# A change to a kernel

A Trainium2 kernel in Tile. Each change is traced through the code before it is run; then its result is given, and at the end why.

## The inputs

From the reference program:

~~~python
kernel_name = 'mk_hybrid_d2_jaxref_r8_e64ec9'
~~~

The reference program's inputs, by name, type and shape:

~~~text
L0_attn_a_hidden_states: float32 [4, 1024, 128]
L0_attn_a_Wq: float32 [128, 128]
L0_attn_a_Wf: float32 [128, 128]
L0_attn_a_Wi: float32 [128, 128]
L0_attn_a_Wo: float32 [128, 128]
L0_attn_b_Wq: float32 [128, 128]
L0_attn_b_Wk: float32 [128, 128]
L0_attn_b_Wv: float32 [128, 1024]
L0_attn_b_Wo: float32 [1024, 128]
L0_ffn_gate_weight: float32 [8, 128]
L0_ffn_ln_gamma: float32 [128]
L0_ffn_ln_beta: float32 [128]
L0_ffn_wi: float32 [8, 128, 512]
L0_ffn_wo: float32 [8, 512, 128]
L0_ffn_conf_w1: float32 [64, 128]
L0_ffn_conf_b1: float32 [64]
L0_ffn_conf_w2: float32 [1, 64]
L0_ffn_conf_b2: float32 [1]
L0_ffn_comp_w: float32 [1, 128]
L0_ffn_comp_b: float32 [1]
L1_attn_a_Wq: float32 [128, 128]
L1_attn_a_bq: float32 [128]
L1_attn_a_Wk: float32 [128, 128]
L1_attn_a_bk: float32 [128]
L1_attn_a_Wv: float32 [128, 128]
L1_attn_a_bv: float32 [128]
L1_attn_a_Wo: float32 [128, 128]
L1_attn_a_bo: float32 [128]
L1_attn_b_W_attn: float32 [128, 384]
L1_attn_b_b_attn: float32 [384]
L1_attn_b_W_proj: float32 [128, 128]
L1_attn_b_b_proj: float32 [128]
L1_attn_b_temperature: float32 [1]
L1_ffn_w1_w: float32 [512, 128]
L1_ffn_w1_s: float32 [512]
L1_ffn_w2_w: float32 [512, 128]
L1_ffn_w2_s: float32 [512]
L1_ffn_h1_w: float32 [512, 512]
L1_ffn_h1_s: float32 [512]
L1_ffn_h2_w: float32 [512, 512]
L1_ffn_h2_s: float32 [512]
L1_ffn_w3_w: float32 [128, 512]
L1_ffn_w3_s: float32 [128]
~~~

## The kernel

This version passes the check below. Parts that the changes do not touch are left out, as marked.

~~~python
import math
from collections import deque
from contextlib import ExitStack, contextmanager
from functools import partial
import numpy as np
import concourse.bass as bass
import concourse.tile as tile
from concourse import mybir
from concourse._compat import with_exitstack
from concourse.masks import make_identity
F32 = mybir.dt.float32
I32 = mybir.dt.int32
# ... lines 13 to 16 left out
P = 128
B, T = 4, 1024
NB = T // P
NT = B * NB
H = 16
# ... lines 22 to 27 stand in the diff
BIG = 1e30
class Core:
    def __init__(self, ctx: ExitStack, tc: tile.TileContext):
        self.tc, self.nc = tc, tc.nc
        nc = tc.nc
        self.const = ctx.enter_context(tc.tile_pool(name="const", bufs=1))
        self.x = self.const.tile([P, NT, P], F32, name="x")
        self.ident = self.const.tile([P, P], F32, name="ident")
        make_identity(nc, self.ident)
        self.ones = self.const.tile([P, P], F32, name="ones")
        nc.gpsimd.memset(self.ones, 1.0)
        self.turn = 0
    @contextmanager
    def psum(self, name, singles, doubles):
        space = bass.MemoryType.PSUM
        with (
            self.tc.tile_pool(name=f"{name}_ps1", bufs=singles, space=space) as self.ps1,
            self.tc.tile_pool(name=f"{name}_ps2", bufs=doubles, space=space) as self.ps2,
        ):
            yield
# ... lines 48 to 51 left out
    def evacuate(self, out, in_):
        self.turn += 1
        if self.turn % 2:
            self.nc.scalar.copy(out, in_)
        else:
            self.nc.vector.tensor_copy(out, in_)
    def transpose(self, dst, srcs, scale=None):
        for i in range(0, len(srcs), 4):
            part = srcs[i : i + 4]
            ps = self.bank()
            for j, src in enumerate(part):
                self.nc.tensor.transpose(ps[:, j * P : (j + 1) * P], src, self.ident)
            n = len(part) * P
            if scale is None:
                self.evacuate(dst[:, i * P : i * P + n], ps[:, :n])
            else:
                self.nc.scalar.activation(dst[:, i * P : i * P + n], ps[:, :n], AF.Copy, scale=scale)
# ... lines 69 to 96 left out
    def normed(self, pool, b, bufs=2):
# ... lines 98 to 102 left out
    def load(self, pool, name, ap, engine=None):
        t = pool.tile(list(ap.shape), F32, tag=name, name=name)
        (engine or self.nc.sync).dma_start(t, ap)
        return t
    def add_to_x(self, t, ps):
        self.nc.vector.tensor_add(self.x[:, t, :], self.x[:, t, :], ps)
def gated_linear_attention(k: Core, wqf_d, wi_d, wo_rep_d, x_d, prepare, after):
    nc, tc = k.nc, k.tc
    scale = DK ** (-0.5)
    with tc.tile_pool(name="gla_w", bufs=1) as wp, tc.tile_pool(name="gla", bufs=2) as pool:
# ... lines 113 to 129 left out
        ready = {}
# ... lines 131 to 170 left out
        def values(b, j):
            v = k.banks()
            for c in range(2):
                nc.tensor.matmul(
                    v[:, c * 512 : (c + 1) * 512],
                    lhsT=wi_rep[:, j, :],
                    rhs=ready[b][0][:, c * 512 : (c + 1) * 512],
                    start=True,
                    stop=True,
                )
            return v
        columns = [(b, j) for b in range(B) for j in range(DK)]
        following = iter(())
        for _ in front(0):
# ... lines 185 to 187 left out
        for n in range(len(columns) + 2):
            if n < len(columns):
                b, j = columns[n]
                _, qT, aT, kT = ready[b]
# ... lines 192 to 198 left out
                if j == 0:
                    ahead = front(b + 1) if b + 1 < B else iter(())
                next(ahead, None)
                if j == DK - 1:
                    next(ahead, None)
                if n + 1 < len(columns):
                    coming = values(*columns[n + 1])
                s = pool.tile([P, T], F32, tag="s", name="s", bufs=4)
                nc.vector.tensor_tensor_scan(s, aT, u, 0.0, ALU.mult, ALU.add)
                nc.gpsimd.tensor_mul(s, qT, s)
                seen[n] = s
                for _ in range(3):
                    next(following, None)
            if n >= 2:
# ... lines 213 to 216 left out
                for t in range(NB):
                    cut = slice(t * P, (t + 1) * P)
                    nc.tensor.matmul(
                        out[b][:, cut], lhsT=s[:, cut], rhs=wo_rep[:, j, :], start=(j == 0 and t % 4 == 0),
                        stop=(j == DK - 1), skip_group_check=True,
                    )
                if j == DK - 1:
                    rows = k.x[:, b * NB : (b + 1) * NB, :].rearrange("p t d -> p (t d)")
                    nc.vector.tensor_add(rows, rows, out.pop(b))
                    for _ in following:
                        pass
                    following = after(pool, b)
# ... lines 229 to 235 stand in the diff
        self.beta = k.load(pool, "beta", beta_d)
        self.wi_d, self.wo_d = wi_d, wo_d
        self.less = pool.tile([P, NE], F32, name="less")
        nc.gpsimd.iota(
            self.less, [[1, NE]], base=-NE, channel_multiplier=0, allow_small_or_imprecise_dtypes=True
        )
        self.spare = pool.tile([P, NT], F32, name="spare")
        nc.gpsimd.iota(
            self.spare, [[P, NT]], base=NSLOT, channel_multiplier=1, allow_small_or_imprecise_dtypes=True
        )
        self.before = pool.tile([P, P], F32, name="before")
        nc.gpsimd.affine_select(
            out=self.before, in_=k.ones, pattern=[[1, P]], compare_op=ALU.is_ge, fill=0.0,
            base=-1, channel_multiplier=-1,
        )
        self.carry = pool.tile([P, NE, NB], F32, name="carry")
# ... lines 252 to 266 stand in the diff
                k.load(pool, f"wi{e}", self.wi_d[e]),
                k.load(pool, f"wo{e}", self.wo_d[e].rearrange("(c p) h -> p c h", p=P)),
            )
            for e in range(NE)
        ]
def dispatch(k: Core, m: Experts, pool, name, b, tags):
    nc = k.nc
# ... lines 274 to 279 stand in the diff
        nc.vector.memset(m.taken, 0.0)
        m.sent.clear()
    mv = tile_of("mv", [P, NB, 2])
    for t in range(NB):
# ... lines 284 to 286 left out
    yield
    var = mv[:, :, 1]
    ve = tile_of("ve", [P, 2, NB])
    r = tile_of("r", [P, 2, NB])
    c = tile_of("c", [P, 2, NB])
# ... lines 292 to 299 left out
    nc.vector.tensor_scalar(c, c, -0.5, 1.5, ALU.mult, ALU.add)
    nc.vector.tensor_mul(r, r, c)
    nc.vector.tensor_mul(r[:, 1], r[:, 1], r[:, 0])
    shift = tile_of("shift", [P, 2, NB])
    for i in range(2):
# ... lines 305 to 322 stand in the diff
    for t in range(NB):
        nc.tensor.matmul(
            lg_ps[:, t * NE : (t + 1) * NE], lhsT=zT[:, t * P : (t + 1) * P], rhs=m.gateT,
            start=True, stop=True,
        )
    lg = tile_of("lg", shape)
    nc.vector.tensor_copy(lg, lg_ps[:, : NB * NE].rearrange("p (t e) -> p t e", e=NE))
    top = tile_of("top")
    nc.vector.tensor_reduce(top, lg, AX.X, ALU.max)
    top_b = top.unsqueeze(2).to_broadcast(shape)
    less_b = m.less.unsqueeze(1).to_broadcast(shape)
    onehot = tile_of("onehot", shape)
    nc.vector.tensor_tensor(onehot, lg, top_b, ALU.is_equal)
    nc.vector.tensor_mul(onehot, onehot, less_b)
    who = tile_of("who")
    nc.vector.tensor_reduce(who, onehot, AX.X, ALU.min)
    nc.vector.tensor_tensor(onehot, less_b, who.unsqueeze(2).to_broadcast(shape), ALU.is_equal)
    nc.vector.tensor_tensor(lg, lg, top_b, ALU.subtract)
    nc.scalar.activation(lg, lg, AF.Exp)
    yield
    flat = onehot.rearrange("p t e -> p (t e)")
    ps = k.bank()
    n = NB * NE
    nc.tensor.matmul(ps[:, :n], lhsT=m.before, rhs=flat, start=True, stop=True)
    nc.tensor.matmul(ps[:, n : 2 * n], lhsT=k.ones, rhs=flat, start=True, stop=True)
# ... lines 348 to 354 stand in the diff
    nc.vector.tensor_sub(counts[:, 0], counts[:, 0], counts[:, 1])
    nc.vector.tensor_add(counts[:, 1, :, 0], counts[:, 1, :, 0], m.taken)
    nc.vector.tensor_tensor_scan(
        ranks.rearrange("p e t -> p (e t)"), m.carry.rearrange("p e t -> p (e t)"),
        counts[:, 1].rearrange("p e t -> p (e t)"), 0.0, ALU.mult, ALU.add,
    )
    nc.vector.tensor_copy(m.taken, ranks[:, :, NB - 1])
    yield
    nc.vector.tensor_add(ranks, ranks, counts[:, 0])
    nc.vector.tensor_mul(ranks, ranks, onehot.rearrange("p t e -> p e t"))
    rank = tile_of("rank")
# ... lines 366 to 372 stand in the diff
    to = tile_of("to")
    nc.vector.tensor_add(to, base, rank)
    nc.vector.tensor_sub(to, to, spare)
    nc.vector.tensor_mul(to, to, keep)
# ... lines 377 to 389 stand in the diff
        )
        k.tc.declare_no_dep(sent.ins, group=f"sent_{name}", reason="rows of their own")
        m.sent.append(sent.ins.name)
# ... lines 393 to 417 stand in the diff
    def inner(e, givenT):
        hps = k.banks()
        for c in range(NI // P):
            nc.tensor.matmul(
                hps[:, c * CAP : (c + 1) * CAP], lhsT=weights[e][0][:, c * P : (c + 1) * P], rhs=givenT,
                start=True, stop=True,
            )
        hid = pool.tile([P, NI // P, CAP], F32, tag="hid", name="hid")
        nc.scalar.activation(hid.rearrange("p c s -> p (c s)"), hps, AF.Gelu)
        return hid
    def outer(e, hid):
        ops = k.bank()
        for a in range(CAP // P):
            for c in range(NI // P):
                nc.tensor.matmul(
# ... lines 433 to 443 stand in the diff
        if e + 2 < NE:
            ready.append(turned(e + 2))
# ... lines 446 to 465 stand in the diff
        self.by_head = near > 1
        self.q = [pool.tile([P, T], F32R, name=f"{name}_q{i}") for i in range(held)]
# ... lines 468 to 476 stand in the diff
            for t in tiles:
                clear = clears.memset(t.bitcast(F32), value)
                for before in behind:
                    k.tc.add_manual_dep(
                        clear.ins, before,
                        mybir.DependencyInfo(mybir.DependencyClass.Sync, mybir.DependencyReason.DATA),
                    )
        with ExitStack() as stack:
            tmp = scratch or stack.enter_context(k.tc.tile_pool(name=f"{name}_set", bufs=1))
            full = tmp.tile([P, 2, P], F32, name="full")
            nc.gpsimd.memset(full, 0.0)
            nc.gpsimd.tensor_copy(full[:, 0, :], k.ident)
            nc.gpsimd.affine_select(
                out=full[:, 1, :], in_=full[:, 1, :], pattern=[[1, P]], compare_op=ALU.is_ge,
                fill=-BIG, base=0, channel_multiplier=-1,
            )
            low = tmp.tile([P, 2, P], F32R, name="low")
            nc.gpsimd.tensor_copy(low, full)
            for g in range(2):
                for a in range(2):
                    loads.dma_start(
# ... lines 498 to 501 left out
        nc.gpsimd.affine_select(
            out=self.mask, in_=self.mask, pattern=[[-1, 512]], compare_op=ALU.is_ge, fill=-BIG,
            base=512 - P, channel_multiplier=1,
        )
    def lay_out(self, b, which, hi, lo):
        rows = self.images[b % 2][which][:, self.at :, :].rearrange("h (d a) t -> h d a t", a=4)
        for a in range(4):
            part = (lo if a >= 2 else hi) if which == 0 else (lo if a % 2 else hi)
            self.k.nc.sync.dma_start(rows[:, :, a, :], part.bitcast(F32))
    def load(self, n):
        b, p = divmod(n, H // 2)
        for which, tiles in ((0, self.q), (1, self.k_)):
            skip = self.at if which or not self.by_head else 0
            for g in range(2):
                self.k.nc.sync.dma_start(
                    tiles[n % self.held].bitcast(F32)[64 * g + skip : 64 * g + self.at + 4 * DK, :],
                    self.images[b % 2][which][2 * p + g, skip:, :],
                )
    def product(self, out, n, g, queries, keys, stationary, last, stop=True):
        rows = slice(64 * g, 64 * g + self.rows + 2 * last)
# ... lines 522 to 525 left out
    def hide(self, ps, g):
        for a in range(2):
            part = self.halves[64 * g : 64 * g + 64, a]
# ... lines 529 to 532 left out
    def maxima(self, n, pool, steps):
        k, nc = self.k, self.k.nc
        nm = pool.tile([P, 2, 2, NB], F32, tag="nm", name="nm", bufs=3)
        for i, c in steps:
            cols = min(512, (i + 1) * P - 512 * c)
            for g in range(2):
# ... lines 539 to 543 left out
                to = nm[:, c, g, i : i + 1]
# ... lines 545 to 590 left out
        for _ in range(min(n, len(later))):
# ... lines 592 to 596 left out
    for _ in range(len(BY_QUERY) * 3):
        next(ahead, None)
    late = None
# ... lines 600 to 632 left out
    for part in late:
# ... lines 634 to 638 left out
def causal_attention(k: Core, pairs: Pairs, wq_d, wk_d, wv_d, wo_d, after):
# ... lines 640 to 642 left out
    with (
        tc.tile_pool(name="ca", bufs=1) as one,
        tc.tile_pool(name="ca_s", bufs=2) as two,
        tc.tile_pool(name="ca_e", bufs=4) as work,
        tc.tile_pool(name="ca_ps", bufs=4, space=space) as k.ps1,
        tc.tile_pool(name="ca_pse", bufs=1, space=space) as ps_e,
        tc.tile_pool(name="ca_pso", bufs=1, space=space) as ps_o,
    ):
# ... lines 651 to 655 left out
        def prologue(b):
            xnT = k.normed(two, b, 1)
            normal[b] = xnT
            for which, w in enumerate((wq, wk)):
                hi = two.tile([P, T], F32R, tag="hi", name="hi", bufs=1)
                lo = two.tile([P, T], F32R, tag="lo", name="lo", bufs=1)
                for c in range(2):
                    cut = slice(c * 512, (c + 1) * 512)
# ... lines 664 to 671 left out
        held = {}
        def values(b, r):
            v = two.tile([P, NB, 4, dv], F32, tag="v", name="v")
            held[b, r] = v
            def piece(t):
                ps = k.bank()
                for i in range(2):
                    nc.tensor.matmul(
                        ps[:, i * 256 : (i + 1) * 256],
                        lhsT=normal[b][:, (t + i) * P : (t + i + 1) * P],
                        rhs=wv[:, r * 256 : (r + 1) * 256],
                        start=True, stop=True,
                    )
                nc.scalar.copy(v[:, t : t + 2].rearrange("p t h d -> p (t h d)"), ps)
            return [partial(piece, t) for t in range(0, NB, 2)]
        def project(b, r, c, ctxt):
            acc = held["acc", c]
# ... lines 689 to 695 left out
        def add(b, c):
            ps = k.bank()
            for t in range(4):
                cut = slice(t * P, (t + 1) * P)
                nc.tensor.transpose(ps[:, cut], held["acc", c][:, cut], k.ident)
            at = b * NB + 4 * c
            rows = k.x[:, at : at + 4, :].rearrange("p t d -> p (t d)")
            nc.vector.tensor_add(rows, rows, ps)
# ... lines 704 to 710 stand in the diff
                held["o"] = [ps_o.tile([P, 512], F32, tag=f"o{i}", name=f"o{i}") for i in range(2)]
                held["e"] = es
                if r == 0:
                    held["acc", c] = two.tile([P, 512], F32, tag=f"acc{c}", name=f"acc{c}", bufs=1)
            outs, v = held["o"], held[b, r]
            total = held["e"]
# ... lines 717 to 719 left out
            def product(which):
                for i in range(4):
                    nc.tensor.matmul(
                        outs[which][32 * i : 32 * i + 32, skip:],
                        lhsT=v[:, j, i, 32 * which : 32 * which + 32],
# ... lines 725 to 727 left out
            def first():
                product(0)
                if end:
                    nc.scalar.copy(raw[:, 0, :], outs[0])
            def second():
                product(1)
                if j:
                    for i in range(2):
                        to = total[i][:, :, skip:]
                        nc.gpsimd.tensor_add(to, to, es[i][:, :, : 512 - skip])
                if c == 0 and j == 0:
                    nb, nr = divmod(b * 4 + r + 1, 4)
                    if nb < B:
                        return values(nb, nr)
                if not end:
                    return
                nc.scalar.copy(raw[:, 1, :], outs[1])
                def sums():
# ... lines 746 to 751 left out
                    nc.scalar.copy(raw[:, 2, :], ps)
                def invert(t):
                    part = raw[:, 2, t * P : (t + 1) * P]
                    nc.vector.reciprocal(part, part)
                ctxt = two.tile([P, 2, 512], F32, tag="ctx", name="ctx")
# ... lines 757 to 760 left out
                todo.append(partial(project, b, r, c, ctxt))
                if r == 3:
                    todo.append(partial(add, b, c))
                    if c:
                        todo.append(partial(follow, b))
                return todo
            return first, second
        softmax_attention(
# ... lines 769 to 795 stand in the diff
        self.wk = k.load(pool, "aa_wk", wk_d)
        self.wv = k.load(pool, "aa_wv", wv_d)
        self.bq = k.load(pool, "aa_bq", bq_d)
        self.bk = k.load(pool, "aa_bk", bk_d)
        self.bv = k.load(pool, "aa_bv", bv_d)
        self.wo = k.load(pool, "aa_wo", wo_d)
        self.bo = k.load(pool, "aa_bo", bo_d)
        self.scale = k.load(pool, "aa_scale", temp_d.partition_broadcast(P))
def alibi_attention(k: Core, pairs: Pairs, weights: AlibiWeights):
    nc, tc = k.nc, k.tc
    space = bass.MemoryType.PSUM
    with (
        tc.tile_pool(name="aa", bufs=1) as one,
        tc.tile_pool(name="aa_s", bufs=2) as two,
        tc.tile_pool(name="aa_e", bufs=4) as work,
        tc.tile_pool(name="aa_ps", bufs=3, space=space) as k.ps1,
        tc.tile_pool(name="aa_pse", bufs=2, space=space) as ps_e,
        tc.tile_pool(name="aa_pso", bufs=1, space=space) as ps_o,
    ):
        wq, wk, wv, wo = weights.wq, weights.wk, weights.wv, weights.wo
        bq, bk, bv, bo, scale = weights.bq, weights.bk, weights.bv, weights.bo, weights.scale
        nc.vector.reciprocal(scale, scale)
        nc.vector.tensor_scalar_mul(scale, scale, 1.0 / math.sqrt(DK))
        ps = k.bank()
        nc.tensor.matmul(ps[:1, :P], lhsT=bv, rhs=wo, start=True, stop=True)
        nc.vector.tensor_add(bo, bo, ps[:1, :P])
        vs = [one.tile([P, NB, H, 32], F32, name=f"v{i}") for i in range(2)]
        def clear(v):
            nc.gpsimd.memset(v[:, :, :, DK:], 0.0)
            nc.gpsimd.memset(v[:, :, :, DK : DK + 1], 1.0)
        def prologue(b):
            xnT = k.normed(two, b, 1)
            for which, (w, bias) in enumerate(((wq, bq), (wk, bk))):
                hi = two.tile([P, T], F32R, tag="hi", name="hi", bufs=1)
                lo = two.tile([P, T], F32R, tag="lo", name="lo", bufs=1)
                for c in range(2):
                    cut = slice(c * 512, (c + 1) * 512)
# ... lines 833 to 855 left out
        held = {}
        def consume(b, r, c, j, es):
            skip = max(j - 4 * c, 0) * P
            end = j == 4 * c + 3
            if j == 0:
                held["o"] = ps_o.tile([P, 512], F32, tag="o", name="o")
                if r == 0:
                    held["ctx", c] = two.tile([P, 4, H, DK], F32, tag="ctx", name="ctx")
# ... lines 864 to 866 left out
            def second():
# ... lines 868 to 877 left out
                def divide():
                    ps = k.bank()
                    for i in range(4):
                        cut = slice(i * P, (i + 1) * P)
                        nc.tensor.transpose(ps[:, cut], o_sb[:, cut], k.ident)
                    got = ps.rearrange("p (t h d) -> p t h d", t=4, d=32)
                    sums = two.tile([P, 4, 4], F32, tag="sums", name="sums")
                    nc.vector.reciprocal(sums, got[:, :, :, DK])
                    nc.vector.tensor_mul(
                        ctxt[:, :, 4 * r : 4 * r + 4, :],
                        got[:, :, :, :DK],
                        sums.unsqueeze(3).to_broadcast([P, 4, 4, DK]),
# ... lines 890 to 893 left out
                def project():
# ... lines 895 to 900 left out
                    rows = k.x[:, at : at + 4, :].rearrange("p t d -> p (t d)")
                    nc.vector.tensor_add(rows, rows, ps)
# ... lines 903 to 905 left out
        softmax_attention(
            k, pairs, work, ps_e, 1.0, partial(pairs.maxima, pool=two, steps=BY_QUERY), prologue, consume,
            False, deque(),
        )
class Rotary:
    def __init__(self, k: Core, pool, wq_d, bq_d, wqs_d, bqs_d, wkkv_d, bkkv_d, wo_d, bo_d, cosT_d, sinT_d, cos_d, sin_d, block_d):
        self.k = k
        self.wq = k.load(pool, "ra_wq", wq_d)
        self.wqs = k.load(pool, "ra_wqs", wqs_d)
        self.wkkv = k.load(pool, "ra_wkkv", wkkv_d)
        self.bq = k.load(pool, "ra_bq", bq_d)
        self.bqs = k.load(pool, "ra_bqs", bqs_d)
# ... lines 918 to 928 stand in the diff
        xn = pool.tile([P, NB, P], F32, tag="ra_xn", name="ra_xn", bufs=1)
        for i in range(0, NB, 4):
            k.layernorm(pool, xn[:, i : i + 4, :], x[:, i : i + 4, :], 4)
            yield
        nc.gpsimd.tensor_add(x, x, self.bo.to_broadcast([P, NB, P]))
        xnT = pool.tile([P, T], F32, tag="ra_xnT", name="ra_xnT", bufs=1)
        k.transpose(xnT, [xn[:, t, :] for t in range(NB)])
        yield
        qT = pool.tile([P, T], F32, tag="ra_qT", name="ra_qT", bufs=1)
        for c in range(2):
            cut = slice(c * 512, (c + 1) * 512)
            ps = k.banks()
            for i, w in enumerate((self.wq, self.wqs)):
                nc.tensor.matmul(
                    ps[:, i * 512 : (i + 1) * 512], lhsT=w, rhs=xnT[:, cut], start=True, stop=True
                )
            other = pool.tile([P, 512], F32, tag="ra_other", name="ra_other", bufs=1)
            nc.vector.scalar_tensor_tensor(
                qT[:, cut], ps[:, :512], self.bq, self.cosT[:, cut], ALU.add, ALU.mult
            )
            nc.vector.scalar_tensor_tensor(
                other, ps[:, 512:], self.bqs, self.sinT[:, cut], ALU.add, ALU.mult
            )
            nc.gpsimd.tensor_add(qT[:, cut], qT[:, cut], other)
            yield
        kk = pool.tile([P, NB, P], F32, tag="ra_kk", name="ra_kk", bufs=1)
        v = pool.tile([P, NB, P], F32, tag="ra_v", name="ra_v", bufs=1)
        for t in range(NB):
# ... lines 957 to 962 left out
            for to, at, table in ((kk[:, t, :], 0, self.cos), (ks, P, self.sin)):
                nc.vector.tensor_mul(
                    to.rearrange("p (h d) -> p h d", d=DK),
                    ps[:, at : at + P].rearrange("p (h d) -> p h d", d=DK),
                    table[:, t, :].unsqueeze(1).to_broadcast([P, H, DK]),
                )
            nc.scalar.copy(v[:, t, :], ps[:, 2 * P : 3 * P])
            nc.gpsimd.tensor_add(kk[:, t, :], kk[:, t, :], ks)
            if t % 4 == 3:
                yield
        ps = k.bank()
# ... lines 974 to 978 left out
        nc.vector.tensor_mul(vk, ps[:, :P], self.block)
        yield
        ps = k.bank()
# ... lines 982 to 984 left out
        yield
        for i in range(0, NB, 4):
# ... lines 987 to 989 left out
                    ps[:, t * P : (t + 1) * P], lhsT=qT[:, (i + t) * P : (i + t + 1) * P], rhs=kvo,
                    start=True, stop=True,
                )
            rows = x[:, i : i + 4, :].rearrange("p t d -> p (t d)")
# ... lines 994 to 1018 stand in the diff
        ps = k.bank()
        nc.tensor.transpose(ps[:1, :P], each, k.ident)
        some = pool.tile([1, 1], F32, name="ff_some", bufs=1)
        nc.vector.tensor_reduce(some, ps[:1, :P], AX.X, ALU.max)
# ... lines 1023 to 1040 stand in the diff
            for name, ap in self.weights_d.items()
        }
def dense_layer(k: Core, f: Dense, name, before=None, out_d=None):
    flag = k.nc.values_load(f.inexact[0:1, 0:1], min_val=0, max_val=1)
    with k.tc.If(flag == 0) as whole:
        dense_parts(k, f, name, True, before, out_d)
    with whole.Else():
        dense_parts(k, f, name, False, before, out_d)
def dense_parts(k: Core, f: Dense, name, exact, before, out_d):
# ... lines 1050 to 1053 left out
    with tc.tile_pool(name=f"ff_{name}{n_parts}", bufs=2) as pool, tc.tile_pool(name=f"ff_{name}{n_parts}w", bufs=1) as wp:
        w = f.short if exact else f.load(k, wp)
        def parts(tag, shape, bufs):
            return [
                pool.tile(shape, kind, tag=f"{tag}{i}", name=f"{tag}{i}", bufs=bufs) for i in range(n_parts)
            ]
        normal = {}
        def norm(b):
            xn = pool.tile([P, NB, P], F32, tag="xn", name="xn", bufs=1)
            for i in range(0, NB, 4):
                k.layernorm(pool, xn[:, i : i + 4, :], k.x[:, b * NB + i : b * NB + i + 4, :], 4)
                yield
            to = parts("xnT", [P, T], 1)
            for i in range(0, NB, 4):
                ps = k.bank()
                for j in range(4):
                    nc.tensor.transpose(ps[:, j * P : (j + 1) * P], xn[:, i + j, :], k.ident)
# ... lines 1071 to 1073 left out
        def split(to, value, pool_does=False):
# ... lines 1075 to 1086 left out
        def lot(n):
# ... lines 1088 to 1092 left out
            cut = slice(half * 512, (half + 1) * 512)
            h = parts("h", [P, nc_h, 512], 3)
            for o in range(nc_h):
# ... lines 1096 to 1104 left out
                to = gate if exact else h[0][:, o, :]
# ... lines 1106 to 1141 left out
            rows = k.x[:, at : at + 4, :]
            nc.vector.tensor_add(
                rows.rearrange("p t d -> p (t d)"), rows.rearrange("p t d -> p (t d)"), ps
            )
            if out_d is not None:
                nc.sync.dma_start(
                    out_d[b, cut, :].rearrange("(t p) d -> p t d", p=P), rows
                )
            yield
        def all_before():
            for b in range(B):
                yield from before(pool, b)
        ahead = all_before() if before else iter(())
        for _ in range(16):
            next(ahead, None)
        lots = [lot(n) for n in range(2 * B)]
        for tick in range(5 * B + 2):
            for lane in range(2):
                n, stage = divmod(tick - 2 * lane, 5)
                if 0 <= n < B:
                    next(lots[2 * n + lane])
                next(ahead, None)
@with_exitstack
def kernel_body(ctx: ExitStack, tc: tile.TileContext, a: dict, out: bass.AP):
    k = Core(ctx, tc)
    dram = ctx.enter_context(tc.tile_pool(name="dram", bufs=1, space=bass.MemoryType.DRAM))
    wp = ctx.enter_context(tc.tile_pool(name="moe_w", bufs=1))
    if True:
# ... lines 1170 to 1183 stand in the diff
            gated_linear_attention(
# ... lines 1185 to 1220 stand in the diff
    "ra_wq", "ra_bq", "ra_wqs", "ra_bqs", "ra_wkkv", "ra_bkkv", "ra_wo", "ra_bo",
    "ra_cosT", "ra_sinT", "ra_cos", "ra_sin", "ra_block",
]
_ALIBI = [
    "aa_wq", "aa_wk", "aa_wv", "aa_bq", "aa_bk", "aa_bv", "aa_wo", "aa_bo", "aa_temp",
]
def _split(v):
    v = np.asarray(v, np.float32)
    hi = ((v.view(np.uint32) + np.uint32(0x800)) & np.uint32(0xFFFFF000)).view(np.float32)
    return hi, (v - hi).astype(np.float32)
def _alibi_rows():
    start = 2.0 ** (-(2.0 ** (-(math.log2(H) - 3))))
    slopes = np.float32([start * start**i for i in range(H)])
    tile_of, place = np.divmod(np.arange(T), P)
    q = np.zeros((H, NEAR, T), np.float32)
    kk = np.zeros((NEAR, T), np.float32)
    steps = P * (np.arange(NB)[:, None] - tile_of[None, :])
    q[:, :NB], q[:, NB : 2 * NB] = _split(slopes[:, None, None] * steps.astype(np.float32))
    kk[:NB] = kk[NB : 2 * NB] = tile_of[None, :] == np.arange(NB)[:, None]
# ... lines 1240 to 1244 left out
def _swapped(w):
    return w.reshape(*w.shape[:-1], -1, 2)[..., ::-1].reshape(w.shape)
def _columns(v):
    return v.reshape(-1, P).T
def _rotary_tables():
    freqs = (1.0 / np.float32(10000.0) ** np.arange(0, DK, 2, dtype=np.float32)).astype(np.float32)
    angles = np.arange(T, dtype=np.float32)[:, None] * freqs[None, :]
    cos = np.repeat(np.cos(angles), 2, axis=1)
    sin = np.repeat(np.sin(angles), 2, axis=1) * np.tile(np.float32([-1.0, 1.0]), DK // 2)
    return np.tile(cos, (1, H)).astype(np.float32), np.tile(sin, (1, H)).astype(np.float32)
def _layout(i):
    cos, sin = _rotary_tables()
    by_tile = lambda t: t.reshape(NB, P, -1).transpose(1, 0, 2)
    block = np.kron(np.eye(H), np.ones((DK, DK))) / math.sqrt(DK)
    wa, ba = i["L1_attn_b_W_attn"], i["L1_attn_b_b_attn"]
    ra = {n: i[f"L1_attn_a_{n}"] for n in ("Wq", "bq", "Wk", "bk", "Wv", "bv", "Wo", "bo")}
    wo = i["L0_attn_a_Wo"].reshape(H, 1, DK, P)
    qrows, krows = _alibi_rows()
# ... lines 1263 to 1286 left out
        "ra_cos": by_tile(cos[:, :DK]),
        "ra_sin": by_tile(sin[:, :DK]),
# ... lines 1289 to 1328 left out
~~~

## The check

Each version is built for the chip and then run in the instruction-level simulator with its race detector on. The run must end, and the outputs must be finite and agree with the reference within bounds. A version can fail by a data race, a semaphore race, a deadlock, NaN or inf, wrong values, a read of memory that it has not written, or a refusal by the build. The simulator fills memory that was never written with NaN and refuses most reads of bytes that still belong to an earlier tile. Tile gives a tile its slot at its first write; tiles of one tag take their slots in the order in which the code first writes them, while other ready work may be reordered; a deadlock over slots is found when the kernel is built.

## Change 1, to the kernel above

~~~diff
--- before.py
+++ after.py
@@ -22,6 +22,7 @@
 DK = P // H
 NE, CAP, NI = 8, 256, 512
 NSLOT = NE * CAP
+ROW = P + 2
 NH = 512
 NEAR = 2 * NB + 4
 EPS = 1e-5
@@ -229,7 +230,7 @@
         for _ in following:
             pass
 class Experts:
-    def __init__(self, k: Core, pool, dram, gateT_d, gamma_d, beta_d, wi_d, wo_d):
+    def __init__(self, k: Core, pool, tmp, dram, gateT_d, gamma_d, beta_d, wi_d, wo_d):
         nc = k.nc
         self.gateT = k.load(pool, "gateT", gateT_d)
         self.gamma = k.load(pool, "gamma", gamma_d)
@@ -252,15 +253,24 @@
         nc.gpsimd.memset(self.carry, 1.0)
         nc.gpsimd.memset(self.carry[:, :, 0:1], 0.0)
         self.taken = pool.tile([P, NE], F32, name="taken")
-        self.weight = pool.tile([P, NT], F32, name="weight")
-        self.slot = pool.tile([P, NT], I32, name="slot")
-        self.slots = dram.tile([NSLOT + NT * P, P], F32, name="slots")
+        self.token = pool.tile([P, NT], I32, name="token")
+        nc.gpsimd.iota(self.token, [[P, NT]], base=0, channel_multiplier=1)
         self.sent = []
-        self.answers = [dram.tile([NSLOT, P], F32, name=f"answers{i}") for i in range(2)]
-        zero = pool.tile([P, P], F32, name="zero")
+        self.slots = [dram.tile([NSLOT + NT * P, ROW], F32, name=f"slots{i}") for i in range(2)]
+        self.back = [dram.tile([NT * P + NSLOT, P], F32, name=f"back{i}") for i in range(2)]
+        blank = tmp.tile([P, NSLOT // P, ROW], F32, name="blank")
+        nc.gpsimd.memset(blank, 0.0)
+        nc.gpsimd.iota(
+            blank.bitcast(I32)[:, :, P], [[P, NSLOT // P]], base=NT * P, channel_multiplier=1
+        )
+        zero = tmp.tile([P, 8, P], F32, name="zero")
         nc.gpsimd.memset(zero, 0.0)
-        for i in range(NSLOT // P):
-            nc.scalar.dma_start(self.slots[i * P : (i + 1) * P, :], zero)
+        for i in range(2):
+            nc.scalar.dma_start(self.slots[i][:NSLOT, :].rearrange("(n p) f -> p n f", p=P), blank)
+            for t in range(0, NT, 8):
+                nc.scalar.dma_start(
+                    self.back[i][t * P : (t + 8) * P, :].rearrange("(n p) f -> p n f", p=P), zero
+                )
     def load(self, k: Core, pool):
         return [
             (
@@ -274,6 +284,7 @@
     cut = slice(b * NB, (b + 1) * NB)
     x = k.x[:, cut, :]
     shape = [P, NB, NE]
+    slots = m.slots[int(name)]
     def tile_of(name, shape=(P, NB), dtype=F32):
         return pool.tile(list(shape), dtype, tag=f"d_{name}", name=f"d_{name}", bufs=1)
     if b == 0:
@@ -305,18 +316,19 @@
         nc.vector.scalar_tensor_tensor(shift[:, i], r[:, i], -1.0, mv[:, :, 0], ALU.mult, ALU.mult)
     nc.vector.tensor_scalar_add(r[:, 0], r[:, 0], 1.0)
     yield
-    z = pool.tile([P, NB, P], F32, tag=tags[0], name="z", bufs=1)
+    z = pool.tile([P, NB, ROW], F32, tag=tags[0], name="z", bufs=1)
+    nc.vector.tensor_copy(z.bitcast(I32)[:, :, P], m.token[:, cut])
     for to, i in ((z, 1), (x, 0)):
         for t in range(NB):
             nc.scalar.activation(
-                to[:, t, :], x[:, t, :], AF.Identity, bias=shift[:, i, t : t + 1], scale=r[:, i, t : t + 1]
+                to[:, t, :P], x[:, t, :], AF.Identity, bias=shift[:, i, t : t + 1], scale=r[:, i, t : t + 1]
             )
         yield
     zT = pool.tile([P, T], F32, tag=tags[1], name="zT", bufs=1)
     for i in range(0, NB, 4):
         ps = k.bank()
         for j in range(4):
-            nc.tensor.transpose(ps[:, j * P : (j + 1) * P], z[:, i + j, :], k.ident)
+            nc.tensor.transpose(ps[:, j * P : (j + 1) * P], z[:, i + j, :P], k.ident)
         nc.scalar.activation(zT[:, i * P : (i + 4) * P], ps, AF.Identity, bias=m.beta, scale=m.gamma)
     yield
     lg_ps = k.bank()
@@ -348,7 +360,7 @@
     by_expert = ps[:, : 2 * n].rearrange("p (i t e) -> p i e t", i=2, e=NE)
     counts = tile_of("counts", [P, 2, NE, NB])
     nc.vector.tensor_copy(counts, by_expert)
-    weight = m.weight[:, cut]
+    weight = tile_of("weight")
     nc.vector.tensor_reduce(weight, lg, AX.X, ALU.add)
     nc.vector.reciprocal(weight, weight)
     ranks = tile_of("ranks", [P, NE, NB])
@@ -366,7 +378,7 @@
     nc.vector.tensor_reduce(rank, ranks.rearrange("p e t -> p t e"), AX.X, ALU.add)
     keep = tile_of("keep")
     nc.vector.tensor_scalar(keep, rank, float(CAP), None, ALU.is_lt)
-    nc.vector.tensor_mul(weight, weight, keep)
+    nc.vector.tensor_mul(z[:, :, P + 1], weight, keep)
     base = tile_of("base")
     nc.vector.tensor_scalar(base, who, float(NE), float(CAP), ALU.add, ALU.mult)
     spare = m.spare[:, cut]
@@ -377,13 +389,10 @@
     nc.vector.tensor_add(to, to, spare)
     to_i = pool.tile([P, NB], I32, tag="d_to_i", name="d_to_i", bufs=2)
     nc.vector.tensor_copy(to_i, to)
-    nc.vector.tensor_mul(rank, rank, keep)
-    nc.vector.tensor_add(base, base, rank)
-    nc.vector.tensor_copy(m.slot[:, cut], base)
     yield
     for t in range(NB):
         sent = nc.gpsimd.indirect_dma_start(
-            out=m.slots,
+            out=slots,
             out_offset=bass.IndirectOffsetOnAxis(ap=to_i[:, t : t + 1], axis=0),
             in_=z[:, t, :],
             in_offset=None,
@@ -393,25 +402,28 @@
         k.tc.add_to_no_dep_group(f"sent_{name}", sent.ins)
         if t % 4 == 3:
             yield
-def experts(k: Core, m: Experts, which, weights, pool, meanwhile=lambda: None):
-    nc, x = k.nc, k.x
-    answers = m.answers[which]
+def experts(k: Core, m: Experts, which, weights, pool, early=lambda: None, late=lambda: None):
+    nc, tc = k.nc, k.tc
+    def behind(load, names):
+        for name in names:
+            tc.add_manual_dep(
+                load.ins, name,
+                mybir.DependencyInfo(mybir.DependencyClass.Sync, mybir.DependencyReason.DATA),
+            )
     given = []
     for e in range(NE):
-        t = pool.tile([P, CAP // P, P], F32, tag="given", name="given", bufs=NE)
+        t = pool.tile([P, CAP // P, ROW], F32, tag="given", name="given", bufs=NE)
         load = nc.sync.dma_start(
-            t, m.slots[e * CAP : (e + 1) * CAP, :].rearrange("(a p) f -> p a f", p=P)
+            t, m.slots[which][e * CAP : (e + 1) * CAP, :].rearrange("(a p) f -> p a f", p=P)
         )
-        for name in m.sent:
-            k.tc.add_manual_dep(
-                load.ins, name,
-                mybir.DependencyInfo(mybir.DependencyClass.Sync, mybir.DependencyReason.DATA),
-            )
+        behind(load, m.sent)
         given.append(t)
+    early()
+    home = []
     def turned(e):
         ps = k.bank()
         for a in range(CAP // P):
-            nc.tensor.transpose(ps[:, a * P : (a + 1) * P], given[e][:, a, :], k.ident)
+            nc.tensor.transpose(ps[:, a * P : (a + 1) * P], given[e][:, a, :P], k.ident)
         givenT = pool.tile([P, CAP], F32, tag="givenT", name="givenT", bufs=3)
         nc.vector.tensor_scalar(givenT, ps[:, :CAP], m.gamma, m.beta, ALU.mult, ALU.add)
         return givenT
@@ -433,11 +445,20 @@
                     ops[:, a * P : (a + 1) * P], lhsT=hid[:, c, a * P : (a + 1) * P],
                     rhs=weights[e][1][:, c, :], start=(c == 0), stop=(c == NI // P - 1),
                 )
-        answer = pool.tile([P, CAP // P, P], F32, tag="answer", name="answer")
-        nc.vector.tensor_copy(answer.rearrange("p a f -> p (a f)"), ops[:, :CAP])
-        nc.sync.dma_start(
-            answers[e * CAP : (e + 1) * CAP, :].rearrange("(a p) f -> p a f", p=P), answer
-        )
+        answer = pool.tile([P, CAP // P, P], F32, tag="answer", name="answer", bufs=4)
+        for a in range(CAP // P):
+            nc.vector.tensor_scalar(
+                answer[:, a, :], ops[:, a * P : (a + 1) * P], given[e][:, a, P + 1 : P + 2], None, ALU.mult
+            )
+            sent = nc.gpsimd.indirect_dma_start(
+                out=m.back[which],
+                out_offset=bass.IndirectOffsetOnAxis(ap=given[e].bitcast(I32)[:, a, P : P + 1], axis=0),
+                in_=answer[:, a, :],
+                in_offset=None,
+            )
+            tc.declare_no_dep(sent.ins, group=f"home{which}", reason="rows of their own")
+            tc.add_to_no_dep_group(f"home{which}", sent.ins)
+            home.append(sent.ins.name)
     ready = [turned(0), turned(1)]
     hid = inner(0, ready.pop(0))
     for e in range(NE):
@@ -446,20 +467,22 @@
         nxt = inner(e + 1, ready.pop(0)) if e + 1 < NE else None
         outer(e, hid)
         hid = nxt
-    meanwhile()
-    for t in range(NT):
-        got = pool.tile([P, P], F32, tag="got", name="got", bufs=4)
-        nc.gpsimd.indirect_dma_start(
-            out=got,
-            out_offset=None,
-            in_=answers,
-            in_offset=bass.IndirectOffsetOnAxis(ap=m.slot[:, t : t + 1], axis=0),
+    for b in range(B):
+        got = pool.tile([P, NB, P], F32, tag="got", name="got", bufs=B)
+        load = nc.sync.dma_start(
+            got, m.back[which][b * T : (b + 1) * T, :].rearrange("(t p) f -> p t f", p=P)
         )
-        nc.vector.scalar_tensor_tensor(
-            x[:, t, :], got, m.weight[:, t : t + 1], x[:, t, :], ALU.mult, ALU.add
-        )
+        behind(load, home)
+        rows = k.x[:, b * NB : (b + 1) * NB, :]
+        nc.vector.tensor_add(rows, rows, got)
+    late()
 class Pairs:
-    def __init__(self, k: Core, pool, dram, name, held, near):
+    @staticmethod
+    def room(dram, name, near):
+        return [
+            [dram.tile([H, near + 4 * DK, T], F32, name=f"{name}_{s}{i}") for s in "qk"] for i in range(2)
+        ]
+    def __init__(self, k: Core, pool, images, name, held, near):
         nc = k.nc
         self.k, self.name, self.at, self.held = k, name, near, held
         self.rows = 62
@@ -468,9 +491,7 @@
         self.k_ = [pool.tile([P, T], F32R, name=f"{name}_k{i}") for i in range(held)]
         self.halves = pool.tile([P, 2, 2, P], F32R, name="halves")
         self.mask = pool.tile([P, 512], F32, name="mask")
-        self.images = [
-            [dram.tile([H, near + 4 * DK, T], F32, name=f"{name}_{s}{i}") for s in "qk"] for i in range(2)
-        ]
+        self.images = images
     def set_up(self, clears, loads, scratch=None, behind=()):
         k, nc, name = self.k, self.k.nc, self.name
         for tiles, value in ((self.q, 0.0), (self.k_, 1.0)):
@@ -704,7 +725,7 @@
         beside = deque()
         def follow(b):
             pieces = after(two, b)
-            beside.extend([lambda: None, *([lambda: next(pieces, None)] * 12)])
+            beside.extend([lambda: None, *([lambda: next(pieces, None)] * 24)])
         def consume(b, r, c, j, es):
             skip = max(j - 4 * c, 0) * P
             if j == 0:
@@ -769,27 +790,19 @@
             k, pairs, work, ps_e, 1.0 / math.sqrt(DK), partial(pairs.maxima, pool=two, steps=BY_QUERY),
             prologue, consume, True, beside,
         )
-def alibi_rows(k: Core, pairs: Pairs, qrows_d, krows_d):
-    nc, tc = k.nc, k.tc
-    with tc.tile_pool(name="aa_rows", bufs=2) as pool:
-        krows = pool.tile([P, T], F32, tag="rows", name="krows")
-        nc.sync.dma_start(krows[:NEAR, :], krows_d)
-        krows_r = pool.tile([P, T], F32R, tag="rows_r", name="krows_r")
-        nc.vector.tensor_copy(krows_r[:NEAR, :], krows[:NEAR, :])
-        for i, t in enumerate(pairs.k_):
-            for g in range(2):
-                nc.sync.dma_start(
-                    t.bitcast(F32)[64 * g : 64 * g + NEAR, :], krows_r.bitcast(F32)[:NEAR, :]
-                )
-        for h in range(0, H, 4):
-            qrows = pool.tile([P, T], F32, tag="rows", name="qrows")
-            nc.sync.dma_start(qrows[: 4 * NEAR, :], qrows_d[h : h + 4].rearrange("h r t -> (h r) t"))
-            qrows_r = pool.tile([P, T], F32R, tag="rows_r", name="qrows_r")
-            nc.vector.tensor_copy(qrows_r[: 4 * NEAR, :], qrows[: 4 * NEAR, :])
-            for i in range(2):
-                nc.sync.dma_start(
-                    pairs.images[i][0][h : h + 4, :NEAR, :], qrows_r.bitcast(F32)[: 4 * NEAR, :]
-                )
+def alibi_rows(k: Core, pool, qrows_d, krows_d, images, krows_r):
+    parts = [(krows_d, [krows_r])] + [
+        (qrows_d[h : h + 4].rearrange("h r t -> (h r) t"), [i[0][h : h + 4, :NEAR, :] for i in images])
+        for h in range(0, H, 4)
+    ]
+    for of, to in parts:
+        rows = pool.tile([P, T], F32, tag="d_zT", name="rows", bufs=1)[: of.shape[0], :]
+        k.nc.sync.dma_start(rows, of)
+        yield
+        k.nc.vector.tensor_copy(rows.bitcast(F32R), rows)
+        for out in to:
+            k.nc.sync.dma_start(out.bitcast(F32), rows)
+        yield
 class AlibiWeights:
     def __init__(self, k: Core, pool, wq_d, wk_d, wv_d, bq_d, bk_d, bv_d, wo_d, bo_d, temp_d):
         self.wq = k.load(pool, "aa_wq", wq_d)
@@ -918,11 +931,11 @@
         self.bkkv = k.load(pool, "ra_bkkv", bkkv_d)
         self.wo = k.load(pool, "ra_wo", wo_d)
         self.bo = k.load(pool, "ra_bo", bo_d.partition_broadcast(P))
-        self.cosT = k.load(pool, "ra_cosT", cosT_d, k.nc.scalar)
-        self.sinT = k.load(pool, "ra_sinT", sinT_d, k.nc.scalar)
-        self.cos = k.load(pool, "ra_cos", cos_d, k.nc.scalar)
-        self.sin = k.load(pool, "ra_sin", sin_d, k.nc.scalar)
-        self.block = k.load(pool, "ra_block", block_d, k.nc.scalar)
+        self.cosT = k.load(pool, "ra_cosT", cosT_d)
+        self.sinT = k.load(pool, "ra_sinT", sinT_d)
+        self.cos = k.load(pool, "ra_cos", cos_d)
+        self.sin = k.load(pool, "ra_sin", sin_d)
+        self.block = k.load(pool, "ra_block", block_d)
     def pieces(self, pool, b):
         k, nc = self.k, self.k.nc
         x = k.x[:, b * NB : (b + 1) * NB, :]
@@ -994,25 +1007,29 @@
             nc.vector.tensor_add(rows, rows, ps)
         yield
 class Dense:
-    def __init__(self, k: Core, weights_d):
+    def __init__(self, k: Core, dram, weights_d):
         self.inexact = k.const.tile([1, 1], I32, name="inexact")
         self.weights_d = dict(zip(("w1", "w2", "h1", "h2", "w3"), weights_d))
+        self.short_d = {
+            name: dram.tile(list(ap.shape), F32R, name=f"ff_{name}r") for name, ap in self.weights_d.items()
+        }
     def look(self, k: Core, pool):
         nc = k.nc
         found = pool.tile([P, 16], F32, name="ff_found", bufs=1)
         nc.gpsimd.memset(found, 0.0)
-        parts = [ap.rearrange("(c p) o -> c p o", p=P)[c] for ap in self.weights_d.values()
-                 for c in range(ap.shape[0] // P)]
-        for i, part in enumerate(parts):
+        parts = [
+            (ap[c * P : (c + 1) * P, :], self.short_d[name][c * P : (c + 1) * P, :])
+            for name, ap in self.weights_d.items() for c in range(ap.shape[0] // P)
+        ]
+        for i, (part, part_r) in enumerate(parts):
             n = part.shape[1]
             w = pool.tile([P, 512], F32, tag="ff_look", name="ff_look")
             nc.sync.dma_start(w[:, :n], part)
             short = pool.tile([P, 512], F32R, tag="ff_short", name="ff_short")
             nc.scalar.copy(short[:, :n], w[:, :n])
+            nc.sync.dma_start(part_r.bitcast(F32), short.bitcast(F32)[:, :n])
             nc.gpsimd.tensor_sub(w[:, :n], w[:, :n], short.bitcast(F32)[:, :n])
-            nc.scalar.activation(
-                short.bitcast(F32)[:, :n], w[:, :n], AF.Abs, accum_out=found[:, i : i + 1]
-            )
+            nc.scalar.activation(w[:, :n], w[:, :n], AF.Abs, accum_out=found[:, i : i + 1])
             yield
         each = pool.tile([P, 1], F32, name="ff_each", bufs=1)
         nc.vector.tensor_reduce(each, found, AX.X, ALU.max)
@@ -1023,18 +1040,17 @@
         nc.vector.tensor_scalar(some, some, 0.0, None, ALU.is_gt)
         nc.vector.tensor_copy(self.inexact, some)
         yield
-    def ready(self, k: Core, pool, loads, s1_d, s2_d, t1_d, t2_d, s3_d):
+    def ready(self, k: Core, pool, s1_d, s2_d, t1_d, t2_d, s3_d):
+        self.short = {}
+        for name, ap in self.short_d.items():
+            view = ap.rearrange("(c p) o -> p c o", p=P)
+            self.short[name] = pool.tile(list(view.shape), F32R, name=f"ff_{name}s")
+            k.nc.sync.dma_start(self.short[name].bitcast(F32), view.bitcast(F32))
         self.s1 = k.load(pool, "ff_s1", s1_d)
         self.s2 = k.load(pool, "ff_s2", s2_d)
         self.t1 = k.load(pool, "ff_t1", t1_d)
         self.t2 = k.load(pool, "ff_t2", t2_d)
         self.s3 = k.load(pool, "ff_s3", s3_d)
-        self.short = {}
-        for name, w in self.load(k, loads).items():
-            short = pool.tile(list(w.shape), F32R, name=f"ff_{name}s")
-            self.short[name] = short
-            for c in range(w.shape[1]):
-                k.nc.scalar.copy(short[:, c, :], w[:, c, :])
     def load(self, k: Core, pool):
         return {
             name: k.load(pool, f"ff_{name}", ap.rearrange("(c p) o -> p c o", p=P))
@@ -1170,14 +1186,20 @@
         m, weights = [], []
         first = ExitStack()
         side = first.enter_context(tc.tile_pool(name="moe0_w", bufs=1, side="right"))
-        f = Dense(k, [a[n] for n in _DENSE])
+        f = Dense(k, dram, [a[n] for n in _DENSE])
         def beside_gla(pool, b):
             yield from dispatch(k, m[0], pool, "0", b, ("d_z", "d_zT"))
             if b == 0:
                 yield from f.look(k, pool)
+        images = Pairs.room(dram, "aa", NEAR)
+        krows_r = dram.tile([NEAR, T], F32R, name="krows_r")
+        def beside_causal(pool, b):
+            yield from dispatch(k, m[0], pool, "1", b, ("d_z", "d_zT"))
+            if b == 0:
+                yield from alibi_rows(k, pool, a["aa_qrows"], a["aa_krows"], images, krows_r)
         def prepare():
             m.append(
-                Experts(k, wp, dram, a["gateT"], a["gamma"], a["beta"], a["moe_wi"], a["moe_wo"])
+                Experts(k, wp, side, dram, a["gateT"], a["gamma"], a["beta"], a["moe_wi"], a["moe_wo"])
             )
             weights.append(m[0].load(k, side))
         with k.psum("first", 2, 3):
@@ -1185,36 +1207,44 @@
                 k, a["gla_wqf"], a["gla_wi"], a["gla_wo"], a["x"], prepare, beside_gla,
             )
         with tc.tile_pool(name="ca_pairs", bufs=1) as rows:
-            pairs = Pairs(k, rows, dram, "ca", 6, 1)
+            pairs = Pairs(k, rows, Pairs.room(dram, "ca", 1), "ca", 6, 1)
             pairs.set_up(k.nc.gpsimd, k.nc.scalar, rows)
             with k.psum("moe0", 4, 2), tc.tile_pool(name="moe0", bufs=2) as pool:
                 experts(k, m[0], 0, weights[0], pool)
             first.close()
             causal_attention(
                 k, pairs, a["ca_wq"], a["ca_wk"], a["ca_wv"], a["ca_wo"],
-                lambda pool, b: dispatch(k, m[0], pool, "1", b, ("d_z", "d_zT")),
+                beside_causal,
             )
         rows = ctx.enter_context(tc.tile_pool(name="aa_pairs", bufs=1, side="right"))
-        pairs = Pairs(k, rows, dram, "aa", 6, NEAR)
+        pairs = Pairs(k, rows, images, "aa", 6, NEAR)
         aa = []
+        ff_w = ctx.enter_context(tc.tile_pool(name="ff_w", bufs=1, side="right"))
+        third = ExitStack()
+        ra_w = third.enter_context(tc.tile_pool(name="ra_w", bufs=1, side="right"))
+        rotary = []
+        def next_layers():
+            rotary.append(Rotary(k, ra_w, *(a[n] for n in _ROTARY)))
+            f.ready(k, ff_w, *(a[n] for n in _SCALES))
         def last_attention():
             pairs.set_up(k.nc.vector, k.nc.sync, behind=m[0].sent[-1:])
-            alibi_rows(k, pairs, a["aa_qrows"], a["aa_krows"])
+            for t in pairs.k_:
+                for g in range(2):
+                    k.nc.sync.dma_start(
+                        t.bitcast(F32)[64 * g : 64 * g + NEAR, :], krows_r.bitcast(F32)
+                    )
             aa.append(AlibiWeights(k, rows, *(a[n] for n in _ALIBI)))
         with (
             k.psum("moe1", 4, 2), tc.tile_pool(name="moe1", bufs=2) as pool,
             tc.tile_pool(name="moe1_w", bufs=1) as side,
         ):
-            experts(k, m[0], 1, m[0].load(k, side), pool, last_attention)
-        with tc.tile_pool(name="ff_w", bufs=1) as wp:
-            with tc.tile_pool(name="ff_load", bufs=1) as loads:
-                f.ready(k, wp, loads, *(a[n] for n in _SCALES))
-            with k.psum("third", 4, 2), tc.tile_pool(name="ra", bufs=1) as pool:
-                rotary = Rotary(k, pool, *(a[n] for n in _ROTARY))
-                dense_layer(k, f, "0", rotary.pieces)
-            alibi_attention(k, pairs, aa[0])
-            with k.psum("fourth", 4, 2):
-                dense_layer(k, f, "1", None, out)
+            experts(k, m[0], 1, m[0].load(k, side), pool, next_layers, last_attention)
+        with k.psum("third", 4, 2):
+            dense_layer(k, f, "0", rotary[0].pieces)
+        third.close()
+        alibi_attention(k, pairs, aa[0])
+        with k.psum("fourth", 4, 2):
+            dense_layer(k, f, "1", None, out)
 _DENSE = ["ff_w1", "ff_w2", "ff_h1", "ff_h2", "ff_w3"]
 _SCALES = ["ff_s1", "ff_s2", "ff_t1", "ff_t2", "ff_s3"]
 _ROTARY = [
~~~

### Trace

**Step 1, the hunks in order.**
- `ROW = P + 2` = 130 floats, 520 bytes.
- `Experts`: `token` [128, 32] I32; two `slots` [2048+4096, 130]; two `back` [4096+2048, 128]; `blank` and `zero` in the right-side pool `moe0_w`. `weight`, `slot` and `answers` are gone.
- `dispatch`: `slots` chosen by `int(name)`; `z` grows to [128, 8, 130], with the token in column 128 and the weight in column 129.
- `experts`: `given` has `ROW` columns, `answer` has 4 buffers and is scattered on gpsimd into `back`; four dense `got` loads replace 32 gathers.
- `Pairs`: images are passed in. `follow` makes 24 steps.
- `alibi_rows` becomes a generator on tag `d_zT`, with `krows_r` in DRAM.
- Rotary tables load on sync. `Dense` keeps rounded copies in DRAM.
- `ff_w` and `ra_w` move right and open earlier.

**Step 2, indices of the scatter and its return.** `token` is 128·t + p over NT columns. Batch 0, t=0 gives 0..127; batch 2, t=3 is column 19, giving 2432..2559; the last column gives 3968..4095. `got` reads `back[b*T:(b+1)*T]` as `(t p)`: row b·1024 + 128t + p, the same number. `blank` holds 4096 + 128n + p, and its DMA puts it in slot row 128n + p. An empty slot 0 therefore targets row 4096 and slot 2047 targets row 6143, the last row of `back`. No two slots name one row: tokens occur once and dump rows are unique. This matters because the Trainium skill's DMA page says duplicate destinations in one scatter keep one writer only. Dropped tokens go to row 2048 + 128t + p of `slots`, at most 6143, inside 6144.

**Step 3, are all read bytes written?** `given` reads slots 0..2047, covered by `blank`, whose memset precedes its iota on the same tile. Column 129 is 0 there, so an unused slot sends 0. Its input row 0 becomes `beta` after the scale, so Gelu stays finite. `back` rows 0..4095 are zeroed in four DMAs of 1024 rows, t = 0, 8, 16, 24. Dump rows are never read. A dropped token finds 0, as weight·keep gave before.

**Step 4, does anything overwrite z's two extra columns?** The activations write `to[:, t, :P]`; with `to = x` that is the whole row, with `to = z` columns 0..127. The transposes read `z[:, i + j, :P]`. `z[:, :, P + 1]` is written by `tensor_mul(z[:, :, P + 1], weight, keep)` before the scatter loop. Token integers up to 4095 would pass VectorE's fp32 path exactly, the skill giving 2^24 as the limit. The later DMAs have the same dtype on each side and move bits. This closes as correct.

**Step 5, is the removed slot computation still needed?** `rank*keep`, `base+rank` and `m.slot` fed only the gather. `to` is computed above from unmodified `rank` and `base`. No printed reader of `m.slot`, `m.weight` or `answers` remains.

**Step 6, order in DRAM.** Dispatch scatters share a no-dependency group, so each `given` load carries `behind(load, m.sent)`. Pass 1 clears `m.sent` only when it is traced, after pass 0's loads took the names; the tables are separate too. In `experts`, 8·2 = 16 scatters are in `home0` or `home1`, and their names are appended. Could `got` start after only some have landed? All 16 names exist before the `for b in range(B)` loop, and each load waits on all of them. The zero DMAs are outside the group, so the scatter's tracked dependence on them stays. Disjoint rows justify the group itself.

**Step 7, slots of experts' tiles.** `given`: 8 buffers for 8 tiles. `answer`: buffer 5 waits for scatter DMAs of the first, which wait for their own `tensor_scalar`, the `given` load and the zeros. `got`: 4 for 4. No cycle. `tensor_scalar` reads PSUM as its one tensor and an SBUF [128,1] fp32 scalar, writing SBUF: legal. The gpsimd queue scatters from SBUF only.

**Step 8, does the alibi generator finish in 24 steps?** Printed yields in `dispatch`: stats, shift, two for z/x, zT, Exp, taken, to_i, t=3, t=7: 10. The old 12 steps had to cover it, so at most 12 even with a hidden yield. `alibi_rows` has 5 parts of two yields, 10. At most 22 resumptions reach the last DMA, inside 24. Whether `softmax_attention` empties `beside` is in left-out lines; `for part in late` is seen without its body. Batch 0's queue has 25 entries, and a batch has 4·(4+8) = 48 consume steps, so batch 0 has room.

**Step 9, tag `d_zT` with one buffer.** Batch 0's zT is last read by the logits matmuls, before its generator reaches `alibi_rows`. Each `rows` is last read by its output DMAs before the next is first written. The deque keeps batch 1 after batch 0. No cross-wait. Rows 0..19 or 0..79 are loaded and exactly those read. The in-place `tensor_copy(rows.bitcast(F32R), rows)` has source and destination at identical addresses. Even in 2-port mode each port reads and writes its own half; the shifted overlap that the VectorE page warns about is absent.

**Step 10, who writes images and `krows_r` before their readers?** `images[i][0][h:h+4, :20]` for h = 0, 4, 8, 12 covers 16 heads of both images. `krows_r` is written by the first part. `last_attention` reads it after `set_up` fills `k_` with 1.0, so the rows overwrite the fill through tracked tile writes.

**Step 11, Dense.** `look` writes every 128-row part into `short_d`, full width n; `ready` reads the same tiles. `short` is no longer overwritten by the Abs output, which goes to `w`, so the DMA sends the rounded values. `found` still gets the accumulated sums.

**Step 12, pools and space.** The right stack is `aa_pairs`, `ff_w`, `ra_w`; `third.close()` pops the top one before alibi. `moe0_w` closed earlier. `prepare` uses `side` before its rebinding. In moe1 the new load is about 14 KiB rotary, dense weights (at most 32 KiB with 16 parts), 49152 bytes of pair tiles, about 40 KB moe1 and 32768 weights. With x and the rest this is near 190 KB, up to about 200 KB, under about 212,800. `blank` and `zero` take 12416 bytes in the GLA phase; its total cannot be formed.

**Step 13, weighing.** No fault followed from any printed line. The riskiest new access is the dense read of `back` after grouped scatters, closed by `behind(load, home)`. What remains is the unseen draining of `beside`, the GLA space and builder checks on the bitcast offset operand. The forecast is a pass.

Verdict before the run: it passes the check (chance of passing: 79 in 100).

### Result

The version passed the check.

## Why change 1 passed

A near version produced NaN or inf:

~~~text
NonfiniteError: aa_q0_80 has 20480 nan elements, 38.46153846153847%
~~~

From that version to this one:

~~~diff
--- before.py
+++ after.py
@@ -726,5 +726,5 @@
         def follow(b):
             pieces = after(two, b)
-            beside.extend([lambda: None, *([lambda: next(pieces, None)] * 12)])
+            beside.extend([lambda: None, *([lambda: next(pieces, None)] * 24)])
         def consume(b, r, c, j, es):
             skip = max(j - 4 * c, 0) * P
~~~

The easiest place to break is the step budget in `follow`. The passing kernel wrote the ALiBi rows in a separate call. Now `beside_causal` runs `alibi_rows` behind batch 0's `dispatch`, so the `[lambda: None, ...]` list must resume one generator far enough.

`dispatch` prints 10 yields. `alibi_rows` has 5 parts with two yields each. By that printed count, resumption 12 writes `krows_r`, and resumptions 14, 16, 18 and 20 write the four groups of heads into both images. With 24 the last write is reached. With 12 the generator stops before any `qrows` part, and Python drops the rest silently.

The near run's message fits. A head of `aa_q0` has `near + 4 * DK` = 52 rows of 1024. The rows `:NEAR` are 20·1024 = 20480 elements, and 20480 of 53248 is 38.4615 %. `lay_out` fills only `self.at :`, while `load` takes q from `skip` = 0 under `by_head`, so it reads the 20 missing rows. The message names the tensor, not the head; this reader is likely.

The deciding rule comes from the code: a generator does only the work its `next` calls reach. The stated check supplies the NaN fill.

On a chip. No chip run of this version is shown, and a pass in the simulator leaves that open.

The trace in hindsight. The forecast was right. Step 8 decided it: 10 yields in `dispatch` plus 10 in `alibi_rows`, at most 22 with hidden yields, against 24. The near run confirms that 12 is too few. Step 13 ranked the read of `back` as the riskiest access and left the step count out of its closing line, though step 8 had closed it. Whether `softmax_attention` drains `beside`, and the batch order assumed in step 9, rested on left-out lines. The result settles for this build the draining, the fit in the GLA phase and the bitcast offset operand.

To carry over. When work is appended to a generator that a fixed number of `next` calls drives, count the yields up to its last write against that number, and find which later read would meet the rows left unwritten.
